# Mamba selective-scan mixer, GELU MLP and grouped binary feed-forward layer

A Trainium2 kernel in Tile, and a series of changes to it. Each change is traced through the code, then its result is given.

For each of eight batches, `s1` normalises the input, projects it, applies a three-tap convolution and keeps its results in DRAM tiles. `scan` then runs the selective scan over blocks of 64 or 128 channel rows and, for every batch but the last, stores gated rows to a `yg` DRAM tile, which `s3` loads for the output projection and the GELU MLP; the last batch's gated rows go straight to `last_yg`. The first five batches also pass through `ffn`, whose weights `binarise` turns into signs about a per-group mean. After the constants are set up, every step that `write_down` lists is an `Op` whose `r`, `w` and `claim` lists give its dependencies by tile part and the ring slots it needs. The plan uses those lists to fix the order in which instructions are emitted, and Tile derives the semaphores from that order.

## The inputs

The reference program's inputs, by name, type and shape:

~~~text
x: float32 [8, 384, 32, 32]
L0_conv_ln_w: float32 [384]
L0_conv_ln_b: float32 [384]
L0_conv_in_proj_w: float32 [1536, 384]
L0_conv_conv_w: float32 [768, 3]
L0_conv_conv_b: float32 [768]
L0_conv_x_proj_w: float32 [56, 768]
L0_conv_dt_proj_w: float32 [768, 24]
L0_conv_dt_proj_b: float32 [768]
L0_conv_A_log: float32 [768, 16]
L0_conv_D: float32 [768]
L0_conv_out_proj_w: float32 [384, 768]
L0_conv_mlp_w1: float32 [1536, 384]
L0_conv_mlp_b1: float32 [1536]
L0_conv_mlp_w2: float32 [384, 1536]
L0_conv_mlp_b2: float32 [384]
L0_ffn_W1: float32 [1536, 384]
L0_ffn_b1: float32 [1536]
L0_ffn_W2: float32 [384, 1536]
L0_ffn_b2: float32 [384]
~~~

## The kernel

This version passes the check below. Parts that the changes do not touch are left out, as marked.

~~~python
import heapq
from collections import Counter
from contextlib import ExitStack, contextmanager
import numpy as np
import concourse.bass as bass
import concourse.tile as tile
from concourse import mybir
from concourse._compat import with_exitstack
from concourse.masks import make_identity
F32 = mybir.dt.float32
AF = mybir.ActivationFunctionType
ALU = mybir.AluOpType
AX = mybir.AxisListType
PSUM = bass.MemoryType.PSUM
DRAM = bass.MemoryType.DRAM
P = 128
B, C, L = 8, 384, 1024
KC = C // P
DI = 768
KD = DI // P
NS = 16
R = 24
HID = 1536
KH = HID // P
HK = KH // 2
PER = 2
T = 512
HALVES = [slice(0, T), slice(T, L)]
SQ = 4
DQ = P // SQ
NQUAD = NS // SQ
NJ = DI // DQ
DP = 2 * DQ
NP = DI // DP
G = P // DQ
TG = T // G
POOL_TILES = True
NUM_GROUPS = 5
GS_B = B // NUM_GROUPS
NQ = NUM_GROUPS * GS_B
assert GS_B == 1
EPS_Q = 1e-05
QB = 128.0
Q_LO, Q_HI = -QB + EPS_Q, QB - EPS_Q
E1, E2 = 1e-06, 1e-05
E_FFN = 1e-05
MM = 0.86
SWITCH = 0.26
BATCH = 2
SIGNAL = 0.05
DRAIN = 0.2
IDLE = 0.7
EARLY = 2
FRONTS = 3
PATIENCE = 0.0
SLACK = 1.4
HOST = 0.3
NEAR = 1.0
LEAN = 1.1
LOAD_TABLE = 1.29
def c_act(n):
    return 0.25 + n * 0.00084
def c_dve(n):
    return 0.19 + n * 0.00102
def c_pair(n):
    return 0.19 + n * 0.00188
def c_pool(n):
    return 0.18 + n * 0.00214
class Clock:
    WINDOW, LOW, HIGH = 3.413, 0.4, 0.82
    def __init__(self):
        self.window, self.busy, self.slow = 0, 0.0, True
# ... lines 73 to 84 left out
    def __init__(self, make, bufs):
        self.make = make
        self.free = [0.0] * bufs
        self.made, self.taken = Counter(), Counter()
class Piece:
    def __init__(self, ring, lane, shape, name):
        self.ring, self.lane, self.shape, self.name = ring, lane, shape, name
        self.index, self.real = ring.made[lane], None
        ring.made[lane] += 1
        self.left, self.last = 0, 0.0
        self.parts = {}
    def at(self, k):
        return self.real[:, k, :]
    def __getitem__(self, part):
        return self, part
class Split:
    def __init__(self, make, n, per):
        self.pieces, self.per = [make() for _ in range(n // per)], per
    def at(self, k):
        return self.pieces[k // self.per].real[:, k % self.per, :]
    def __getitem__(self, k):
        return self.pieces[k // self.per][k % self.per]
class Fixed:
    ring = None
    def __init__(self, real):
        self.real, self.parts = real, {}
    def __getitem__(self, part):
        return self, part
class Op:
# ... lines 114 to 117 left out
class Plan:
    ENGINES = ("PE", "ACT", "DVE", "POOL", "SP")
    def __init__(self):
        self.ops = []
        self.prio = (0,)
    @contextmanager
    def lane(self, n):
        prio, self.prio = self.prio, (n, *self.prio[1:])
        yield
        self.prio = prio
    def add(self, engine, cost, emit, r=(), w=(), claim=(), table=None, size=0, others=None):
        op = Op()
        op.engine, op.cost, op.emit, op.table = engine, cost, emit, table
        op.others, op.settle = others or {}, None
        op.size, op.prio = size, (*self.prio, len(self.ops))
        op.next, op.ready, op.tiles = [], 0.0, []
        op.slack = SLACK if self.prio[0] < 0 else 0.0
        deps = set()
        def parts_of(t):
            t, part = t if isinstance(t, tuple) else (t, None)
            if t not in op.tiles:
                op.tiles.append(t)
                if t.ring is not None:
                    t.left += 1
            if part is None:
                if None not in t.parts:
                    t.parts[None] = [None, []]
                return list(t.parts.values())
            if part not in t.parts:
                whole = t.parts.get(None)
                t.parts[part] = [whole[0], list(whole[1])] if whole else [None, []]
            return [t.parts[part]]
        for t in claim:
            t.left += 1
            op.tiles.append(t)
        for t in r:
            for p in parts_of(t):
                if p[0] is not None:
                    deps.add(p[0])
                p[1].append(op)
        for t in w:
            for p in parts_of(t):
                if p[0] is not None:
                    deps.add(p[0])
                deps.update(p[1])
                p[0], p[1] = op, []
        deps.discard(op)
        op.wants = len(deps)
        for d in deps:
            d.next.append(op)
        self.ops.append(op)
        return op
# ... lines 170 to 177 left out
        def taken_by(op):
            return [t for t in op.tiles if t.ring is not None and t.real is None]
# ... lines 180 to 209 left out
        def drop(op, tile):
            op.tiles.remove(tile)
            tile.left -= 1
            if not tile.left:
                heapq.heappush(tile.ring.free, tile.last)
        def ahead(e, now):
            return max(free[e] - now, 0.0) + sum(
                op.cost for op in cands[e] if op.ready <= now + NEAR
            )
# ... lines 219 to 285 left out
class Layer:
    def __init__(self, ctx, tc, a, out):
        self.tc, self.nc, self.a, self.out = tc, tc.nc, a, out
        self.plan = Plan()
        def pool(name, **kw):
            return ctx.enter_context(tc.tile_pool(name=name, bufs=1, **kw))
        self.const = pool("const")
        sbuf, psum, dram = pool("sbuf"), pool("psum", space=PSUM), pool("dram", space=DRAM)
        def ring(tag, bufs, where=sbuf):
            def make(shape, name):
                return where.tile(shape, F32, tag=tag, name=name, bufs=bufs)
            return Ring(make, bufs)
# ... lines 298 to 310 left out
        def handed(name, shape):
            return Fixed(dram.tile(shape, F32, name=name))
# ... lines 313 to 326 left out
        first = psum.tile([P, T], F32, tag="y", name="first", bufs=1)
# ... lines 328 to 335 left out
    def piece(self, ring, shape, name):
        return Piece(self.rings[ring], self.plan.prio[0], shape, name)
    def split(self, ring, n, name):
        return Split(lambda: self.piece(ring, [P, PER, T], name), n, PER)
    def constants(self):
        nc, a, const = self.nc, self.a, self.const
        small = const.tile([P, 3], F32, name="small")
# ... lines 343 to 346 left out
        self.ident = ident = const.tile([P, P], F32, name="ident")
        make_identity(nc, ident)
        self.fold = const.tile([P, DQ], F32, name="fold")
# ... lines 350 to 352 left out
        self.join = const.tile([P, DP + 2 * NS], F32, name="join")
# ... lines 354 to 358 left out
        self.edge, self.edged = const.tile([P, KD, 3], F32, name="edge"), Fixed(None)
        def vec(name, k):
            v = const.tile([P, k], F32, name=f"v_{name}")
            nc.scalar.dma_start(v, a[name])
            return v
# ... lines 364 to 372 left out
        self.conv_w = const.tile([P, KD, 3], F32, name="conv_w")
        nc.scalar.dma_start(self.conv_w, a["conv_w"])
        self.a_neg = const.tile([P, NJ * NQUAD], F32, name="a_neg")
# ... lines 376 to 378 left out
    def load(self, to, view, src, r=(), size=0, cost=0.4):
        self.plan.add(
            "SP", cost, lambda: self.nc.sync.dma_start(view(to.real), src), r=r, w=[to],
            size=size,
        )
    def store(self, dst, frm, view, w, size, cost=0.4):
        t = frm[0] if isinstance(frm, tuple) else frm
        self.plan.add(
            "SP", cost, lambda: self.nc.sync.dma_start(dst, view(t.real)), r=[frm], w=w,
            size=size,
        )
    def rows_moved(self, t, parts, move, r, w):
        n = P // len(parts)
        for i, mem in enumerate(parts):
            self.plan.add(
                "SP", 0.35, lambda i=i, mem=mem: move(t.real[i * n : (i + 1) * n, :], mem),
                r=r, w=w(i), size=4 * n * T,
            )
    def weights(self, ring, k, src, r=()):
        w = self.piece(ring, [P, k, P], ring)
        self.load(w, lambda t: t, src, r=r, size=4 * P * k * P, cost=0.34)
        return w
    def matmuls(self, p, w, t, k0, n, start, stop, r, claim, w0=0):
        def emit():
            for k in range(n):
                self.nc.tensor.matmul(
                    p.real, w.real[:, w0 + k, :], t.at(k0 + k),
                    start=start and k == 0, stop=stop and k == n - 1,
                )
        self.plan.add("PE", n * MM, emit, r=[w, *r], w=[p], claim=claim)
    def mm3(self, w, t, r, claim, name):
        p = self.piece("mm", [P, T], name)
        self.matmuls(p, w, t, 0, KC, True, True, r, claim)
        return p
    def act(self, out, in_, func, cost, r, w, table=None, **kw):
        self.plan.add(
            "ACT", cost,
            lambda: self.nc.scalar.activation(out(), in_(), func, **{
                k: v() if callable(v) else v for k, v in kw.items()
            }),
            r=r, w=w, table=table,
        )
    def affine(self, out, in_, r, w, bias=0.0, scale=1.0, n=T, pool=False):
        nc = self.nc
        plain = isinstance(bias, float) and isinstance(scale, float)
        def on_act():
            if plain and scale == 1.0:
                nc.scalar.copy(out(), in_())
            else:
                nc.scalar.activation(out(), in_(), AF.Identity, bias=bias, scale=scale)
        def on(engine):
            def emit():
                if plain and scale == 1.0:
                    engine.tensor_copy(out(), in_())
                else:
                    engine.tensor_scalar(out(), in_(), scale, bias, ALU.mult, ALU.add)
            return emit
        if pool:
            others = {"POOL": (0.18 + n * 0.00095, on(nc.gpsimd))}
        else:
            others = {"DVE": (c_dve(n), on(nc.vector))}
        extra = 0.0 if plain else 0.09 if isinstance(scale, float) else 0.18
        self.plan.add("ACT", 0.16 + n * 0.00083 + extra, on_act, r=r, w=w, others=others)
    def norm(self, t, eps, scale):
        nc, add = self.nc, self.plan.add
        def columns(src, name):
            p = self.piece("mm", [P, TG], name)
            def emit():
                for k in range(KC):
                    for g in range(G):
                        nc.tensor.matmul(
                            p.real[g * DQ : (g + 1) * DQ, :], self.ones[:, :DQ],
                            src.real[:, k, g * TG : (g + 1) * TG],
                            start=(k == 0), stop=(k == KC - 1),
                        )
            add("PE", 0.9, emit, r=[src], w=[p])
            return p
        def spread(src, name):
            p = self.piece("mm", [P, T], name)
            def emit():
                for g in range(G):
                    one = self.ident[:, g * DQ : g * DQ + 1].to_broadcast([P, P])
                    nc.tensor.matmul(
                        p.real[:, g * TG : (g + 1) * TG], one, src.real, start=True, stop=True
                    )
            add("PE", 0.98, emit, r=[src], w=[p])
            return p
        p_sum = columns(t, "p_sum")
        mean = self.piece("rstd", [P, TG], "mean")
        self.affine(lambda: mean.real, lambda: p_sum.real, [p_sum], [mean], scale=-1.0 / C, n=TG)
        p_mean = spread(mean, "p_mean")
        add("DVE", c_dve(KC * T), lambda: nc.vector.tensor_add(
            t.real, t.real, p_mean.real.unsqueeze(1).to_broadcast([P, KC, T])
        ), r=[p_mean], w=[t])
        sq = self.piece("sq", [P, KC, T], "sq")
        self.act(lambda: sq.real, lambda: t.real, AF.Square, c_act(KC * T), r=[t], w=[sq])
# ... lines 475 to 479 left out
        )
        add("DVE", 0.93, lambda: nc.vector.reciprocal(rstd.real, rstd.real), w=[rstd])
        p_r = spread(rstd, "p_r")
        add("DVE", c_dve(KC * T), lambda: nc.vector.tensor_mul(
            t.real, t.real, p_r.real.unsqueeze(1).to_broadcast([P, KC, T])
        ), r=[p_r], w=[t])
    def s1(self, b):
# ... lines 487 to 490 left out
        def by_pair(name, half, t):
            d = self.dram[name, b]
            for p, piece in enumerate(t.pieces):
                to = d.real[p * PER : (p + 1) * PER, half].rearrange("k p l -> p k l")
                self.plan.add(
                    "SP", 0.4, lambda to=to, piece=piece: self.nc.sync.dma_start(to, piece.real),
                    r=[piece[k] for k in range(PER)], w=[d[half, p]], size=4 * P * PER * T,
                )
        def in_place(t, func, table):
            parts = [t[k] for k in range(KD)]
            for p, piece in enumerate(t.pieces):
                mine = parts[p * PER : (p + 1) * PER]
                self.act(lambda piece=piece: piece.real, lambda piece=piece: piece.real, func,
                         c_act(PER * T), r=parts if p == 0 else mine, w=mine, table=table)
        def normed(half):
            t = self.piece(r_t, [P, KC, T], "t")
            src = a["x"][b][:, HALVES[half]].rearrange("(k p) l -> p k l", p=P)
            with self.plan.lane(14 if b == 1 else 4):
                self.load(t, lambda x: x, src, size=4 * P * KC * T)
                self.norm(t, self.eps_m, (1.0 + E2) / C)
                for k in range(KC):
                    self.affine(
                        lambda k=k: t.real[:, k, :], lambda k=k: t.real[:, k, :], [], [t[k]],
                        self.ln_b[:, k : k + 1], self.ln_w[:, k : k + 1], pool=True,
                    )
            return t
        def gate(half, t):
            z = self.split(r_z, KD, "z")
            for m in range(KD):
                w = self.weights(r_w, KC, a["in_proj_w"][KD + m])
                pm = self.mm3(w, t, [t[k] for k in range(KC)], [z.pieces[m // PER]], "p_z")
                self.affine(
                    lambda m=m, z=z: z.at(m), lambda pm=pm: pm.real, [pm], [z[m]]
                )
            in_place(z, AF.Silu, "silu")
            by_pair("z", half, z)
        for half, cols in enumerate(HALVES):
            t = normed(half)
            xc = self.split(r_x, KD, "xc")
            for m in range(KD):
                w = self.weights(r_w, KC, a["in_proj_w"][m])
                pm = self.mm3(w, t, [t[k] for k in range(KC)], [xc.pieces[m // PER]], "p_in")
                tap = [self.conv_w[:, m, j : j + 1] for j in range(3)]
                self.affine(
                    lambda m=m, xc=xc: xc.at(m), lambda pm=pm: pm.real, [pm], [xc[m]],
                    self.conv_b[:, m : m + 1], tap[2],
                )
                if half == 0:
                    self.affine(
                        lambda m=m: halo.real[:, m, :], lambda pm=pm: pm.real[:, T - 2 :], [pm],
                        [halo[m]], n=2,
                    )
                for s in (1, 2):
                    add("DVE", c_dve(T) + 0.06, lambda m=m, xc=xc, pm=pm, s=s, tap=tap: (
                        nc.vector.scalar_tensor_tensor(
                            xc.at(m)[:, s:], pm.real[:, : T - s], tap[2 - s],
                            xc.at(m)[:, s:], ALU.mult, ALU.add,
                        )
                    ), r=[pm], w=[xc[m]])
            if half:
                def edge():
                    e, one = self.edge[:, :, :2], self.edge[:, :, 2:]
                    w = self.conv_w
                    nc.gpsimd.tensor_mul(e, halo.real, w[:, :, :1].to_broadcast([P, KD, 2]))
                    nc.gpsimd.tensor_mul(one, halo.real[:, :, 1:], w[:, :, 1:2])
                    nc.gpsimd.tensor_add(e[:, :, :1], e[:, :, :1], one)
# ... lines 557 to 564 left out
            by_pair("xc", half, xc)
            p_dbc = self.piece("mm", [P, T], "p_dbc")
            dbc = self.piece("dbc", [P, T], "dbc")
            w = self.weights(r_w, KC, a["x_proj_w"])
            def low(w=w, xc=xc, p_dbc=p_dbc):
                for k in range(KC):
                    for i in range(2):
                        nc.tensor.matmul(
                            p_dbc.real[i * DP : (i + 1) * DP, :],
                            w.real[:, k, i * DP : (i + 1) * DP], xc.at(i * KC + k),
                            start=(k == 0), stop=(k == KC - 1),
                        )
            add("PE", 0.26 + KC * MM, low, r=[w, *all_m], w=[p_dbc], claim=[dbc])
            self.affine(lambda dbc=dbc: dbc.real, lambda p_dbc=p_dbc: p_dbc.real, [p_dbc], [dbc])
            p_all = self.piece("mm", [P, T], "p_all")
            n_all = DP + 2 * NS
            add("PE", MM, lambda dbc=dbc, p_all=p_all: nc.tensor.matmul(
                p_all.real[:n_all, :], self.join, dbc.real, start=True, stop=True
            ), r=[dbc], w=[p_all])
            self.affine(
                lambda dbc=dbc: dbc.real[:n_all, :], lambda p_all=p_all: p_all.real[:n_all, :],
                [p_all], [dbc],
            )
            d = self.dram["rows", b]
            self.store(d.real[:, cols], dbc, lambda x: x[DP:n_all, :], [d[half]], 4 * 2 * NS * T)
            dt = self.split(r_x, KD, "dt")
            for k in range(0, KD, 2):
# ... lines 592 to 595 left out
                ws = [w, w] if k % KC != 2 else [before, w]
                pds = [self.piece("mm", [P, T], "p_dt") for _ in range(2)]
                def two(k=k, pds=pds, dbc=dbc, ws=ws):
                    for i in range(2):
                        rows = slice(i * DQ, (i + 1) * DQ)
                        nc.tensor.matmul(
                            pds[i].real, ws[i].real[rows, (k + i) % KC, :], dbc.real[rows, :],
                            start=True, stop=True,
                        )
                add("PE", MM + 0.2, two, r=[dbc, *dict.fromkeys(ws)], w=pds, claim=[dt.pieces[k // PER]])
                for i in range(2):
                    self.affine(
# ... lines 608 to 637 left out
    def scan(self, b, half, state):
        nc, add = self.nc, self.plan.add
        rows = self.dram["rows", b]
        both = range(2)
        halves = both if half is None else (half,)
        cols = slice(0, L) if half is None else HALVES[half]
        n = cols.stop - cols.start
        wide = L // n
        def load(to, view, src, r, size):
            self.plan.add("SP", 0.53, lambda: nc.sync.dma_start(view(), src), r=r, w=[to],
                          size=size)
        def quad_rows(i):
            r = self.piece(f"bc{i}", [P, n], f"bc{i}")
            src = rows.real[i * SQ : (i + 1) * SQ, cols].unsqueeze(0).to_broadcast([DQ, SQ, n])
            load(r, lambda: r.real, src, [rows[h] for h in halves], 4 * P * n)
            return r
        per_p = G // wide
        b_q, c_q = {}, {}
        for m in range(KC * per_p):
# ... lines 657 to 660 left out
            def rows_of(d, p=p, r0=r0):
                if half is None:
                    all_rows, at = d.real.rearrange("k h p l -> (k h p) l"), 4 * p * P + r0
                    return [all_rows[at : at + G * P - G + 1 : G, :]]
                return [d.real[2 * p + i, half, r0 + x :: G, :] for i in both for x in both]
            def unit(name, p=p):
                r = self.piece(f"{name[0]}r", [P, T], f"{name[0]}r")
                d = self.dram[name, b]
                self.rows_moved(r, rows_of(d), lambda at, mem: nc.sync.dma_start(at, mem),
                                r=[d[h, p] for h in halves], w=lambda i: [r[i]])
                return r
            skip = self.d_pair if half is None else self.d_unit
# ... lines 673 to 678 left out
            for x in range(wide):
                src = d.real[p, r0 + x :: G, at : at + 2 * n].unsqueeze(1)
                load(dtxs[x], lambda x=x, t=dtxs: t.real[:, x].rearrange("p n i -> p (n i)"),
                     src.to_broadcast([DQ, SQ, 2 * n]), [d[p, h] for h in halves], 8 * P * n)
            dts = []
            d = self.dram["dt", b]
            for groups in tiles:
                r = self.piece("dt_r", [P, wide, n], "dt_r")
                for i, (k, g) in enumerate(groups):
                    src = d.real[k * P + g : (k + 1) * P : G, cols].unsqueeze(1)
                    load(r[i], lambda i=i, r=r: r.real[:, i, :],
                         src.to_broadcast([DQ, SQ, n]), [d[h, p] for h in halves], 4 * P * n)
                dts.append(r)
            batch = []
            for q in range(NQUAD):
                if q not in b_q:
                    b_q[q], c_q[q] = quad_rows(q), quad_rows(NQUAD + q)
                u = dtxs if q == NQUAD - 1 else self.piece("u", [P, wide, n, 2], "u")
                self.scan_pair(
                    u, [[(k * G + g) * NQUAD + q for k, g in groups] for groups in tiles],
                    n, dts, dtxs, b_q[q], c_q[q], state, half, self.on_pool(q, m),
                )
                batch.append((q, u))
                if len(batch) < BATCH:
                    continue
                def sums(py=py, batch=batch):
                    for q, u in batch:
                        parts = [u.real[:, 0, h, i] for i in both for h in HALVES] if (
                            half is None) else [u.real[:, x, :, i] for i in both for x in both]
                        for g, hc in enumerate(parts):
                            nc.tensor.matmul(
                                py.real[g * DQ : (g + 1) * DQ, :], self.fold, hc,
                                start=False, stop=(q == NQUAD - 1), skip_group_check=True,
                            )
                with self.plan.lane(-1):
                    add("PE", SWITCH + BATCH * MM, sums, r=[u for _, u in batch], w=[py])
                batch = []
            zr = unit("z")
            if b == B - 1:
                yg = self.last_yg[half]
                add("DVE", c_dve(T), lambda m=m, py=py, zr=zr, yg=yg: nc.vector.tensor_mul(
                    yg.at(m), py.real, zr.real
                ), r=[py, zr], w=[yg[m]])
                continue
            add("DVE", c_dve(T), lambda py=py, zr=zr: nc.vector.tensor_mul(
                zr.real, py.real, zr.real
            ), r=[py], w=[zr])
            d = self.dram["yg", b]
            self.rows_moved(zr, rows_of(d), lambda at, mem: nc.sync.dma_start(mem, at),
                            r=[zr], w=lambda i, m=m, p=p: [d[h, p, m, i] for h in halves])
    def on_pool(self, q, m):
        return q % 2 == 0 or (q == 1 and m % 4 == 0)
    def scan_pair(self, u, cols, n, dts, dtxs, bq, cq, state, half, on_pool):
        nc, add = self.nc, self.plan.add
        wide = len(cols[0])
        parts = [[u[0], u[1]]] if wide == 1 else [[u[0]], [u[1]]]
        def product(t, x, row):
            nc.gpsimd.tensor_mul(
                u.real[:, x], t.real[:, x], row.real.unsqueeze(2).to_broadcast([P, n, 2])
            )
        for x in range(wide):
            add("POOL", c_pair(2 * n), lambda x=x: product(dtxs, x, bq), r=[dtxs[x], bq],
                w=parts[x])
        for t, mine in enumerate(cols):
            da = self.piece("da", [P, wide, n], "da")
            dt_r = dts[t]
            for i, col in enumerate(mine):
                self.act(
                    lambda i=i, da=da: da.real[:, i, :],
                    lambda i=i, dt_r=dt_r: dt_r.real[:, i, :], AF.Exp,
                    0.26 + n * 0.00084, r=[dt_r[i]], w=[da], table="exp",
                    scale=self.a_neg[:, col : col + 1],
                )
            def in_u(i, t=t):
                return u.real[:, 0, :, t] if wide == 1 else u.real[:, t, :, i]
            to = (lambda i: in_u(i)) if on_pool else (
                lambda i, da=da: da.real[:, i, :])
            for i, col in enumerate(mine):
                add("DVE", (0.2 if half else 0.15) + n * 0.00209, lambda i=i, col=col, to=to,
                    da=da, in_u=in_u: nc.vector.tensor_tensor_scan(
                        to(i), da.real[:, i, :], in_u(i),
                        state.real[:, col : col + 1] if half else 0.0, ALU.mult, ALU.add,
                    ), r=[da, u[t]] + ([state[col]] if half else []),
                    w=[u[t] if on_pool else da])
            if half == 0:
                step = mine[1] - mine[0]
                kept = lambda mine=mine, step=step: (
                    state.real[:, mine[0] : mine[1] + 1 : step])
                keep = [state[col] for col in mine]
                if on_pool:
                    add("POOL", 0.2, lambda t=t, kept=kept: nc.gpsimd.tensor_copy(
                        kept(), u.real[:, t, n - 1, :]), r=[u[t]], w=keep)
                else:
                    add("ACT", 0.16, lambda da=da, kept=kept: nc.scalar.copy(
                        kept(), da.real[:, :, n - 1]), r=[da], w=keep)
            if not on_pool:
                def by_dve(t=t, da=da):
                    row = cq.real.unsqueeze(1)
                    if wide == 1:
                        nc.vector.tensor_mul(u.real[:, 0, :, t], da.real[:, 0, :], cq.real)
                    else:
                        nc.vector.tensor_mul(
                            u.real[:, t].rearrange("p n i -> p i n"), da.real,
                            row.to_broadcast([P, wide, n]),
                        )
                add("DVE", 1.21, by_dve, r=[da, cq], w=[u[t]])
        if on_pool:
            for x in range(wide):
                add("POOL", c_pair(2 * n), lambda x=x: product(u, x, cq), r=[cq], w=parts[x])
    def s3(self, b):
        nc, a, add = self.nc, self.a, self.plan.add
        yg_d = self.dram["yg", b]
        for half, cols in enumerate(HALVES):
            t2 = self.piece("t_b", [P, KC, T], "t2")
            if b == B - 1:
                yg = self.last_yg[half]
                late = []
                for m in range(KC):
                    w = self.weights("w6_n" if m == KC - 1 else "w6", KD, a["out_proj_last"][m],
                                     r=[yg[KC]])
                    pm = self.piece("mm", [P, T], "p_out")
                    self.matmuls(pm, w, yg, 0, KD - 1, True, False,
                                 [yg[k] for k in range(KD - 1)], [t2])
                    late.append((w, pm))
            else:
                yg = self.split("yg", KD, "yg")
                for p, piece in enumerate(yg.pieces):
                    src = yg_d.real[p * PER : (p + 1) * PER, half].rearrange("k p l -> p k l")
                    self.plan.add(
                        "SP", 0.4, lambda piece=piece, src=src: nc.sync.dma_start(piece.real, src),
                        r=[yg_d[part] for part in yg_d.parts if part is not None
                           and part[:2] == (half, p)],
                        w=[piece[k] for k in range(PER)], claim=yg.pieces[p:],
                        size=4 * P * PER * T,
                    )
            for m in range(KC):
                if b == B - 1:
                    w, pm = late[m]
                    self.matmuls(pm, w, yg, KD - 1, 1, False, True, [yg[KD - 1]], [t2], KD - 1)
                else:
                    w = self.weights("w6", KD, a["out_proj_w"][m])
                    pm = self.piece("mm", [P, T], "p_out")
                    self.matmuls(pm, w, yg, 0, KD, True, True, [yg[k] for k in range(KD)], [t2])
                self.affine(
                    lambda m=m, t2=t2: t2.real[:, m, :], lambda pm=pm: pm.real, [pm], [t2[m]]
                )
            g = self.split("hid", KH, "g")
            for h in range(KH):
                w = self.weights("w_b", KC, a["mlp_w1"][h])
                pm = self.mm3(w, t2, [t2[m] for m in range(KC)], g.pieces[h // PER :], "p_h")
                self.affine(
                    lambda h=h, g=g: g.at(h), lambda pm=pm: pm.real, [pm], [g[h]],
                    self.mlp_b1[:, h : h + 1],
                )
                if h % HK == HK - 1:
                    self.gelu(g, h + 1 - HK)
            for m in range(KC):
                rows = slice(m * P, (m + 1) * P)
                res = self.piece("res", [P, T], "res")
                self.load(res, lambda t: t, a["x"][b, rows, cols], r=[g[HK]], size=4 * P * T)
                po = self.mlp_out(lambda i, m=m: a["mlp_w2"][m, i], "w6", g, [res], "p_o")
                add("DVE", c_dve(T), lambda m=m, res=res, po=po: (
                    nc.vector.scalar_tensor_tensor(
                        res.real, po.real, self.mlp_b2[:, m : m + 1], res.real, ALU.add, ALU.add
                    )
                ), r=[po], w=[res])
                if b < NQ:
                    mid = self.dram["mid", b]
                    self.store(mid.real[rows, cols], res, lambda t: t, [mid[half, m]], 4 * P * T)
                else:
                    self.store(self.out[b, rows, cols], res, lambda t: t, [], 4 * P * T)
    def gelu(self, g, k0, r=(), **kw):
        parts = [g[k] for k in range(k0, k0 + HK)]
        for i in range(0, HK, PER):
            piece = g.pieces[(k0 + i) // PER]
            mine = parts[i : i + PER]
            self.act(lambda piece=piece: piece.real, lambda piece=piece: piece.real, AF.Gelu,
                     c_act(PER * T), r=[*r, *(parts if i == 0 else mine)], w=mine, table="gelu", **kw)
    def mlp_out(self, src, ring, g, claim, name, r=()):
        po = self.piece("mm", [P, T], name)
        for i in range(2):
            w = self.weights(ring, HK, src(i), r=r)
            for k in range(0, HK, PER):
                need = [g[i * HK + k + j] for j in range(PER)]
                self.matmuls(po, w, g, i * HK + k, PER, i + k == 0, i * HK + k + PER == KH, need,
                             claim, k)
        return po
    def binarise(self, name, kt, n_out):
        nc, add = self.nc, self.plan.add
        gs = n_out // NUM_GROUPS
        used = NUM_GROUPS * gs
        w_d = self.bin[name]
        src = self.a[name].rearrange("(k p) m -> p k m", p=P)
        by_columns = n_out > T
        pieces = [
            (slice(0, kt), slice(i, i + T)) if by_columns else
            (slice(i // T, i // T + KC * T // n_out), slice(0, n_out))
            for i in (range(0, n_out, T) if by_columns else range(0, kt * T, KC * T * T // n_out))
        ]
        def loaded(ks, ms):
            w = self.piece("t_b", [P, ks.stop - ks.start, ms.stop - ms.start], "w")
            self.load(w, lambda t: t, src[:, ks, ms], size=4 * P * KC * T)
            return w
        sums = self.piece("small", [P, NUM_GROUPS, 2], "sums")
        add("DVE", 0.1, lambda: nc.vector.memset(sums.real, 0.0), w=[sums])
        for ks, ms in pieces:
            w = loaded(ks, ms)
            if ks.start == 0:
                pm = self.piece("mm", [P, ms.stop - ms.start], "p_sums")
            def total(ks=ks, w=w, pm=pm):
                for k in range(ks.start, ks.stop):
                    nc.tensor.matmul(
                        pm.real, self.ones, w.real[:, k - ks.start, :],
                        start=(k == 0), stop=(k == kt - 1),
                    )
            add("PE", (ks.stop - ks.start) * MM, total, r=[w], w=[pm])
            if ks.stop == kt:
                def by_group(ms=ms, pm=pm):
                    for g in range(NUM_GROUPS):
                        lo, hi = max(g * gs, ms.start), min((g + 1) * gs, ms.stop)
                        if lo < hi:
                            nc.vector.tensor_reduce(
                                sums.real[:, g, int(lo > g * gs)].unsqueeze(1),
                                pm.real[:, lo - ms.start : hi - ms.start], AX.X, ALU.add,
                            )
                add("DVE", 0.4 + c_dve(ms.stop - ms.start), by_group, r=[pm], w=[sums])
        mean = self.piece("small", [P, NUM_GROUPS], "mean")
        def means():
            nc.vector.tensor_reduce(mean.real, sums.real, AX.X, ALU.add)
            nc.vector.tensor_scalar_mul(mean.real, mean.real, -1.0 / (gs * kt * P))
        add("DVE", 0.4, means, r=[sums], w=[mean])
        for ks, ms in pieces:
            w = loaded(ks, ms)
            m0, n = ms.start, min(ms.stop, used) - ms.start
            def sign(w=w, m0=m0, n=n):
                for g in range(NUM_GROUPS):
                    lo, hi = max(g * gs - m0, 0), min((g + 1) * gs - m0, n)
                    if lo < hi:
                        wg = w.real[:, :, lo:hi]
                        nc.scalar.activation(wg, wg, AF.Sign, bias=mean.real[:, g : g + 1])
            add("ACT", c_act(KC * T) + 0.6, sign, r=[mean], w=[w])
            if m0 + n == used < n_out:
                add("POOL", 0.12, lambda w=w, n=n: nc.gpsimd.memset(w.real[:, :, n:], 0.0), w=[w])
            for m in range(ms.start // P, ms.stop // P):
                self.store(
                    w_d.real[m, :, ks, :], w,
                    lambda t, m=m, m0=m0: t[:, :, m * P - m0 : (m + 1) * P - m0],
                    [w_d[ks.start, m]], 4 * P * (ks.stop - ks.start) * P,
                )
    def quant_scale(self, mx, n):
        nc, add = self.nc, self.plan.add
        m1 = self.piece("small", [P, 1], "m1")
        q = self.piece("small", [P, 4], "q")
        diag, p_max = self.piece("sq", [P, P], "diag"), self.piece("mm", [P, P], "p_max")
        add("DVE", 0.17, lambda: nc.vector.tensor_reduce(m1.real, mx.real, AX.X, ALU.max),
            r=[mx[k] for k in range(n)], w=[m1])
        self.act(lambda: diag.real, lambda: self.ident, AF.Identity, c_act(P), r=[m1], w=[diag],
                 scale=lambda: m1.real)
        add("PE", 0.25, lambda: nc.tensor.matmul(
            p_max.real, self.ones, diag.real, start=True, stop=True
        ), r=[diag], w=[p_max])
        def scale():
            m2 = q.real[:, 3:4]
            nc.vector.tensor_reduce(m2, p_max.real, AX.X, ALU.max)
            nc.vector.tensor_scalar_add(m2, m2, EPS_Q)
            nc.vector.tensor_scalar_mul(q.real[:, 1:2], m2, Q_LO / QB)
            nc.vector.tensor_scalar_mul(q.real[:, 2:3], m2, Q_HI / QB)
            nc.vector.reciprocal(q.real[:, 0:1], m2)
            nc.vector.tensor_scalar_mul(q.real[:, 0:1], q.real[:, 0:1], QB)
        add("DVE", 1.0, scale, r=[p_max], w=[q])
        return q
    def clip(self, view, n, parts, q):
        self.plan.add("POOL", 0.13 + n * 0.0009, lambda: self.nc.gpsimd.tensor_scalar(
            view(), view(), q.real[:, 2:3], q.real[:, 1:2], ALU.min, ALU.max
        ), r=[q], w=parts)
    def ffn(self, b):
# ... lines 955 to 968 left out
        for m in range(KH):
            w = self.weights("w_b", KC, w_d.real[m], r=[w_d[p] for p in need if p[1] == m])
            for h, cols in enumerate(HALVES):
                y = self.piece("res", [P, T], "y1")
                pm = self.mm3(w, tn[h], [tn[h]], [y], "p_y1")
                self.affine(
                    lambda y=y: y.real, lambda pm=pm: pm.real, [pm], [y], self.b1[:, m : m + 1]
                )
                k = 2 * m + h
                add("DVE", 0.67, lambda y=y, k=k: nc.vector.tensor_reduce(
                    mx.real[:, k : k + 1], y.real, AX.X, ALU.max, apply_absolute_value=True
                ), r=[y], w=[mx[k]])
                self.store(y1_d.real[:, m, cols], y, lambda t: t, [y1_d[h, m]], 4 * P * T)
# ... lines 982 to 986 left out
        for h, cols in enumerate(HALVES):
# ... lines 988 to 999 left out
            for m in range(KC):
                pm = self.mlp_out(
                    lambda i, m=m: w_d.real[m][:, i * HK : (i + 1) * HK, :], "w6_n", g, [yh], "p_y2",
                    r=[w_d[p] for p in need if p[1] == m],
                )
                self.affine(
                    lambda m=m, yh=yh: yh.real[:, m, :], lambda pm=pm: pm.real, [pm], [yh[m]],
                    self.b2[:, m : m + 1],
                )
                k = 2 * m + h
                add("DVE", 0.67, lambda m=m, yh=yh, k=k: nc.vector.tensor_reduce(
                    mx2.real[:, k : k + 1], yh.real[:, m, :], AX.X, ALU.max,
                    apply_absolute_value=True,
                ), r=[yh[m]], w=[mx2[k]])
        q2 = self.quant_scale(mx2, KC * 2)
        for h, cols in enumerate(HALVES):
# ... lines 1016 to 1019 left out
            add("POOL", 0.13 + KC * T * 0.0009, lambda yh=yh: nc.gpsimd.tensor_scalar(
                yh.real, yh.real, Q_HI, Q_LO, ALU.min, ALU.max
            ), w=parts)
            for m in range(KC):
                rows = slice(m * P, (m + 1) * P)
                x1 = self.piece("res", [P, T], "x1")
                self.load(x1, lambda x: x, mid.real[rows, cols], r=[mid[h, m], q2],
                          size=4 * P * T)
                add("POOL", c_pool(T), lambda m=m, yh=yh, x1=x1: nc.gpsimd.tensor_add(
                    x1.real, x1.real, yh.real[:, m, :]
                ), r=[yh[m]], w=[x1])
                self.store(self.out[b][rows, cols], x1, lambda x: x, [], 4 * P * T)
    def write_down(self):
        plan = self.plan
# ... lines 1034 to 1048 left out
def metaformer(ctx: ExitStack, tc: tile.TileContext, a, out):
    layer = Layer(ctx, tc, a, out)
    layer.write_down()
    with tc.manual_schedule():
        layer.plan.run()
def _laid_out(i):
    def cols(v):
        v = np.asarray(v)
        return v.reshape(-1, P, *v.shape[1:]).swapaxes(0, 1)
    def blocks(w):
        w = np.asarray(w)
        o, k = w.shape
        return w.reshape(o // P, P, k // P, P).transpose(0, 3, 2, 1)
# ... lines 1062 to 1067 left out
    xw = np.asarray(i[c + "x_proj_w"])
    rows = np.zeros((DP, DI), xw.dtype)
    rows[:R], rows[DQ:] = xw[:R], xw[R:]
    a["x_proj_w"] = rows.reshape(DP, 2, KC, P).transpose(3, 2, 1, 0).reshape(P, KC, P)
    dw = np.asarray(i[c + "dt_proj_w"])
    low = np.zeros((P, DI), dw.dtype)
    low[:R] = low[DQ : DQ + R] = dw.T
    a["dt_proj_w"] = low.reshape(P, 2, KC, P).swapaxes(0, 1)
    D = np.asarray(i[c + "D"]).reshape(KC, 2, DQ, G)
    pair = D.transpose(0, 3, 1, 2)[:, :, :, None, :]
    a["D_pair"] = np.repeat(pair, 2, axis=3).reshape(NP, P).T
    a["D"] = D.reshape(KC, 2, DQ, 2, 2).transpose(0, 3, 1, 4, 2).reshape(KD, P).T
    ow = np.asarray(i[c + "out_proj_w"])
    last = ow.reshape(C, KC, 2, DQ, 2, 2).transpose(0, 1, 4, 2, 5, 3)
    a["out_proj_last"] = blocks(last.reshape(C, DI))
    w2 = blocks(i[c + "mlp_w2"])
    a["mlp_w2"] = w2.reshape(KC, P, 2, HK, P).swapaxes(1, 2)
    al = np.asarray(i[c + "A_log"]).reshape(KD, DQ, G, NQUAD, SQ)
    a["A_log"] = al.transpose(1, 4, 0, 2, 3).reshape(P, NJ * NQUAD)
    for n in ("W1", "W2"):
# ... lines 1088 to 1093 left out
def kernel(**inputs):
# ... lines 1095 to 1100 left out
    for name, v in _laid_out(inputs).items():
        arrays[f"in_{name}"] = v
        args[name] = nc.dram_tensor(
            f"in_{name}", v.shape, mybir.dt.from_np(v.dtype), kind="ExternalInput"
        ).ap()
    out = nc.dram_tensor("out", (B, C, L), F32, kind="ExternalOutput").ap()
# ... lines 1107 to 1111 left out
~~~

## The check

Each version is built for the chip and then run in the instruction-level simulator with its race detector on. The run must end, and the outputs must be finite and agree with the reference within bounds. A version can fail by a data race (a PSUM bank conflict among them), a semaphore race, a deadlock, NaN or inf, wrong values, a read of memory that it has not written, or a refusal by the build. The simulator fills memory that was never written with NaN and refuses most reads of bytes that still belong to an earlier tile. Tile gives a tile its slot at its first write; tiles of one tag take their slots in the order in which the code first writes them, while other ready work may be reordered; a deadlock over slots is found when the kernel is built.

## Change 1, to the kernel above

~~~diff
--- before.py
+++ after.py
@@ -725,7 +725,7 @@
             ), r=[py], w=[zr])
             d = self.dram["yg", b]
             self.rows_moved(zr, rows_of(d), lambda at, mem: nc.sync.dma_start(mem, at),
-                            r=[zr], w=lambda i, m=m, p=p: [d[h, p, m, i] for h in halves])
+                            r=[zr], w=lambda i, m=m: [d[h, m, i] for h in halves])
     def on_pool(self, q, m):
         return q % 2 == 0 or (q == 1 and m % 4 == 0)
     def scan_pair(self, u, cols, n, dts, dtxs, bq, cq, state, half, on_pool):
@@ -879,6 +879,8 @@
             w = self.piece("t_b", [P, ks.stop - ks.start, ms.stop - ms.start], "w")
             self.load(w, lambda t: t, src[:, ks, ms], size=4 * P * KC * T)
             return w
+        lanes = min(kt, G)
+        rows = lanes * DQ
         sums = self.piece("small", [P, NUM_GROUPS, 2], "sums")
         add("DVE", 0.1, lambda: nc.vector.memset(sums.real, 0.0), w=[sums])
         for ks, ms in pieces:
@@ -887,26 +889,31 @@
                 pm = self.piece("mm", [P, ms.stop - ms.start], "p_sums")
             def total(ks=ks, w=w, pm=pm):
                 for k in range(ks.start, ks.stop):
+                    g = k % lanes
                     nc.tensor.matmul(
-                        pm.real, self.ones, w.real[:, k - ks.start, :],
-                        start=(k == 0), stop=(k == kt - 1),
+                        pm.real[g * DQ : (g + 1) * DQ, :], self.ones[:, :DQ],
+                        w.real[:, k - ks.start, :], start=(k < lanes), stop=(k >= kt - lanes),
                     )
-            add("PE", (ks.stop - ks.start) * MM, total, r=[w], w=[pm])
+            add("PE", 0.25 + MM, total, r=[w], w=[pm])
             if ks.stop == kt:
                 def by_group(ms=ms, pm=pm):
                     for g in range(NUM_GROUPS):
                         lo, hi = max(g * gs, ms.start), min((g + 1) * gs, ms.stop)
                         if lo < hi:
                             nc.vector.tensor_reduce(
-                                sums.real[:, g, int(lo > g * gs)].unsqueeze(1),
-                                pm.real[:, lo - ms.start : hi - ms.start], AX.X, ALU.add,
+                                sums.real[:rows, g, int(lo > g * gs)].unsqueeze(1),
+                                pm.real[:rows, lo - ms.start : hi - ms.start], AX.X, ALU.add,
                             )
                 add("DVE", 0.4 + c_dve(ms.stop - ms.start), by_group, r=[pm], w=[sums])
+        p_mean = self.piece("mm", [P, NUM_GROUPS, 2], "p_means")
+        add("PE", 0.3, lambda: nc.tensor.matmul(
+            p_mean.real, self.ones[:rows, :], sums.real[:rows], start=True, stop=True
+        ), r=[sums], w=[p_mean])
         mean = self.piece("small", [P, NUM_GROUPS], "mean")
         def means():
-            nc.vector.tensor_reduce(mean.real, sums.real, AX.X, ALU.add)
-            nc.vector.tensor_scalar_mul(mean.real, mean.real, -1.0 / (gs * kt * P))
-        add("DVE", 0.4, means, r=[sums], w=[mean])
+            nc.vector.tensor_reduce(mean.real, p_mean.real, AX.X, ALU.add)
+            nc.vector.tensor_scalar_mul(mean.real, mean.real, -1.0 / (gs * kt * P * DQ))
+        add("DVE", 0.4, means, r=[p_mean], w=[mean])
         for ks, ms in pieces:
             w = loaded(ks, ms)
             m0, n = ms.start, min(ms.stop, used) - ms.start
~~~

The change keys `scan`'s `yg` stores by half, `m` and `i` without `p`, and has `binarise` sum blocks of `k` in separate 32-row lanes of `pm`, joined by a matmul into `p_mean`. Two things are to be checked: whether the `part[:2] == (half, p)` filter in `s3` still selects every store that fills its piece, and whether `mean` equals the full group sum over its element count.

In a single-half scan `wide` is 2 and `per_p` is 2, so `m` runs 0 to 5; the `out_proj_last` layout puts two `m` under each row block `p`. Each `m` stores four views `r0 + x :: G` of 32 rows, 128 of the 256 rows that one `yg` piece loads. A part is now (half, m, i), so `part[:2] == (half, p)` gives the piece 0 load only `m` = 0.

That load is ready while `m` = 1 is still being scanned. Emitted then, it precedes the `m` = 1 stores in the order from which Tile takes its waits, and half of its DRAM rows are unwritten NaN. Loads 1 and 2 select wrong stores too, but load 0 claims `yg.pieces[0:]` and goes first.

In `binarise`, 32 partitions repeat each lane's sum. A start clears only the quadrants it writes, as the Trainium skill states under "PSUM — Partial Sum Buffer", so lanes do not disturb each other. `p_mean` is DQ times the group sum, and the divisor's `DQ` cancels that; this place holds.

Verdict: it produces NaN or inf.

Result: the version produced NaN or inf.

~~~text
NonfiniteError: yg_d0_70 has 65536 nan elements, 50%
~~~

## Change 2, to the kernel above

~~~diff
--- before.py
+++ after.py
@@ -879,6 +879,8 @@
             w = self.piece("t_b", [P, ks.stop - ks.start, ms.stop - ms.start], "w")
             self.load(w, lambda t: t, src[:, ks, ms], size=4 * P * KC * T)
             return w
+        lanes = min(kt, G)
+        rows = lanes * DQ
         sums = self.piece("small", [P, NUM_GROUPS, 2], "sums")
         add("DVE", 0.1, lambda: nc.vector.memset(sums.real, 0.0), w=[sums])
         for ks, ms in pieces:
@@ -887,11 +889,12 @@
                 pm = self.piece("mm", [P, ms.stop - ms.start], "p_sums")
             def total(ks=ks, w=w, pm=pm):
                 for k in range(ks.start, ks.stop):
+                    g = k % lanes
                     nc.tensor.matmul(
-                        pm.real, self.ones, w.real[:, k - ks.start, :],
-                        start=(k == 0), stop=(k == kt - 1),
+                        pm.real[g * DQ : (g + 1) * DQ, :], self.ones[:, :DQ],
+                        w.real[:, k - ks.start, :], start=(k < lanes), stop=(k >= kt - lanes),
                     )
-            add("PE", (ks.stop - ks.start) * MM, total, r=[w], w=[pm])
+            add("PE", 0.25 + MM, total, r=[w], w=[pm])
             if ks.stop == kt:
                 def by_group(ms=ms, pm=pm):
                     for g in range(NUM_GROUPS):
~~~

The change makes `total` in `binarise` send each block of `k` to one of `lanes` 32-row slices of `pm`, leaving `by_group` and `means` as they were. Two things are to be checked: whether every partition of `pm` that `by_group` reads has been written, and whether each partition of `sums` holds the sum over all `kt` blocks when `means` scales it.

`ffn` reads the first weight as KC blocks per output tile, so that `binarise` has `kt` = 3. Then `lanes = min(kt, G)` is 3, and `g = k % lanes` takes 0, 1 and 2. The three matmuls write `pm.real[g * DQ : (g + 1) * DQ, :]`, which is partitions 0 to 95. `by_group` still reduces `pm.real[:, lo - ms.start : hi - ms.start]`, all 128 partitions.

No op of this tile writes partitions 96 to 127. `pm` is a piece of the `mm` ring, whose slots are reused, so those bytes still belong to earlier PSUM tiles, and the simulator refuses the reduction's read. A chip would be harmed as well: it would put stale sums in those partitions of `sums`, and `mean` is the per-partition bias of `AF.Sign`.

The second place is also broken. With `kt` = 12 there are four lanes, and each partition sums 3 of the 12 blocks, yet `means` divides by all `kt * P` rows. That fault shows only in the outputs compared after the run; the refused read stops the run before then.

Verdict: it reads memory that it has not written, or goes out of bounds.

Result: the version read memory that it had not written, or went out of bounds.

~~~text
RuntimeError: Attempt to read data for psum tensor p_sums_269 (id: 19) accessed memory that's potentially conflicting with
  - p_mean_208 (line 296, id: 8)
  - spare_267 (line 296, id: 18)
~~~

## Change 3, to the kernel above

~~~diff
--- before.py
+++ after.py
@@ -807,7 +807,7 @@
                     self.plan.add(
                         "SP", 0.4, lambda piece=piece, src=src: nc.sync.dma_start(piece.real, src),
                         r=[yg_d[part] for part in yg_d.parts if part is not None
-                           and part[:2] == (half, p)],
+                           and part[0] == half and part[1] // (NP // KC) == p],
                         w=[piece[k] for k in range(PER)], claim=yg.pieces[p:],
                         size=4 * P * PER * T,
                     )
~~~

The change makes `s3` select the `yg_d` parts each `yg` load depends on by `part[1] // (NP // KC) == p` instead of by `part[:2]`. Two things are to be checked: whether the parts selected, under the keys `scan` writes, include every store into the rows loaded, and whether the `claim` of `yg.pieces[p:]` and the ring's order keep each load behind the stores it needs.

`scan` keys its stores `d[h, p, m, i]`, so `part[1]` is the row block, 0 to 2. `NP // KC` is 12 // 3 = 4, and all three blocks divide to 0. The load of piece 0 therefore depends on every `yg` store of its half: 12 for a whole-length scan, 24 for a single-half one. The loads of pieces 1 and 2 select no part at all, so only the ring can hold them.

`Split` makes the three pieces in order in one lane, with consecutive `index` values under one tag. `Ring` counts `made` and `taken` per lane, so that a lane's slots go out in `index` order, and load 0 is the first op that needs piece 0. Load 0 carries `claim=yg.pieces[0:]` and takes the slots of all three; before it is emitted, pieces 1 and 2 have none.

Loads 1 and 2 thus follow load 0, which follows every store of the half. Tile sees those of the stores that write a load's rows as earlier writers of the same DRAM rows and makes the load wait for them. The stores need no `yg` slot, so no circle forms.

Verdict: it passes the check.

Result: the version passed the check.

## Change 4, to the kernel above

~~~diff
--- before.py
+++ after.py
@@ -879,6 +879,8 @@
             w = self.piece("t_b", [P, ks.stop - ks.start, ms.stop - ms.start], "w")
             self.load(w, lambda t: t, src[:, ks, ms], size=4 * P * KC * T)
             return w
+        lanes = min(kt, G)
+        rows = lanes * DQ
         sums = self.piece("small", [P, NUM_GROUPS, 2], "sums")
         add("DVE", 0.1, lambda: nc.vector.memset(sums.real, 0.0), w=[sums])
         for ks, ms in pieces:
@@ -898,15 +900,19 @@
                         lo, hi = max(g * gs, ms.start), min((g + 1) * gs, ms.stop)
                         if lo < hi:
                             nc.vector.tensor_reduce(
-                                sums.real[:, g, int(lo > g * gs)].unsqueeze(1),
-                                pm.real[:, lo - ms.start : hi - ms.start], AX.X, ALU.add,
+                                sums.real[:rows, g, int(lo > g * gs)].unsqueeze(1),
+                                pm.real[:rows, lo - ms.start : hi - ms.start], AX.X, ALU.add,
                             )
                 add("DVE", 0.4 + c_dve(ms.stop - ms.start), by_group, r=[pm], w=[sums])
+        p_mean = self.piece("mm", [P, NUM_GROUPS, 2], "p_means")
+        add("PE", 0.3, lambda: nc.tensor.matmul(
+            p_mean.real, self.ones[:rows, :], sums.real[:rows], start=True, stop=True
+        ), r=[sums], w=[p_mean])
         mean = self.piece("small", [P, NUM_GROUPS], "mean")
         def means():
-            nc.vector.tensor_reduce(mean.real, sums.real, AX.X, ALU.add)
-            nc.vector.tensor_scalar_mul(mean.real, mean.real, -1.0 / (gs * kt * P))
-        add("DVE", 0.4, means, r=[sums], w=[mean])
+            nc.vector.tensor_reduce(mean.real, p_mean.real, AX.X, ALU.add)
+            nc.vector.tensor_scalar_mul(mean.real, mean.real, -1.0 / (gs * kt * P * DQ))
+        add("DVE", 0.4, means, r=[p_mean], w=[mean])
         for ks, ms in pieces:
             w = loaded(ks, ms)
             m0, n = ms.start, min(ms.stop, used) - ms.start
~~~

The change makes `by_group` reduce only the first `rows` partitions of `pm`, adds a ones matmul over `sums` into `p_mean`, and divides by a further `DQ` in `means`, while `total` is unchanged. Two things are to be checked: whether the divisor matches the number of times `p_mean` counts each element, and whether `p_mean` gets its `mm` slot without waiting on a later op.

`total` multiplies by the whole of `self.ones` for every `k` and accumulates into all of `pm`, so each of the 128 partitions already holds the column sum over all `kt` blocks. `by_group` puts the same full group sum S in each of the first `rows` partitions of `sums`. The new matmul contracts those partitions, which gives `rows` times S: 96 S for `kt` = 3 and 128 S for `kt` = 12.

`means` divides by `gs * kt * P * DQ`, and `DQ` is 32. The result is 3 times the true mean for the first weight and 4 times for the second. `AF.Sign` takes it as bias, so every element between the true mean and its multiple gets the wrong sign. Those weights feed `ffn`, and the outputs of the batches below `NQ` = 5 are wrong.

The slot place holds. Each `pm` is released by its own `by_group`, which needs only `pm` and `sums`. The `p_mean` matmul follows them all, and its one reader, `means`, needs nothing later.

Verdict: it gives wrong values.

Result: the version gave wrong values.

~~~text
output 0 (8, 384, 32, 32): relative error 1.929e-01 (under 2e-2 is asked for); farthest at (2, 100, 9, 8): 37.75896453857422 for 67.92389678955078
~~~
